# Macaron network: expert feed-forward stages around linear and softmax attention

A Trainium2 kernel in raw Bass, and a series of changes to it. Each change is traced through the code, then its result is given.

The kernel walks STAGES on every engine: two ffn0 stages around linear attention, then two ffn1 stages around softmax attention, each beginning with a layer norm of X on the vector engine and a transpose into XNT. An expert stage scatters token rows into the DRAM buffer sx by indirect DMA, loads them into XS, multiplies them by the expert weights, stores EO to sy, and gathers the rows back into YG to be added to X. Linear attention uses a scan along the sequence. Softmax attention follows a shared plan of steps with score slots in PS and ring buffers in ARENA, which the expert, linear and softmax stages carve up differently. The engines are ordered only by explicit semaphores, and link() makes the vector engine wait for one of its own instructions.

## The inputs

The reference program's inputs, by name, type and shape:

~~~text
L0_attn_x: float32 [2, 1024, 128]
L0_attn_Wq: float32 [128, 128]
L0_attn_Wk: float32 [128, 128]
L0_attn_Wv: float32 [128, 128]
L0_attn_Wo: float32 [128, 128]
L0_attn_Wg: float32 [16, 128]
L0_attn_bg: float32 [16]
L0_ffn_Wr: float32 [128, 8]
L0_ffn_br: float32 [8]
L0_ffn_W1: float32 [8, 128, 128]
L0_ffn_b1: float32 [8, 128]
L0_ffn_W2: float32 [8, 128, 128]
L0_ffn_b2: float32 [8, 128]
L1_attn_Wq: float32 [128, 128]
L1_attn_bq: float32 [128]
L1_attn_Wk: float32 [128, 128]
L1_attn_bk: float32 [128]
L1_attn_Wv: float32 [128, 128]
L1_attn_bv: float32 [128]
L1_attn_gamma: float32 [128]
L1_attn_beta: float32 [128]
L1_ffn_Wr: float32 [128, 8]
L1_ffn_W1: float32 [8, 128, 512]
L1_ffn_b1: float32 [8, 512]
L1_ffn_W2: float32 [8, 512, 128]
L1_ffn_b2: float32 [8, 128]
~~~

## The kernel

This version passes the check below. Parts that the changes do not touch are left out, as marked.

~~~python
from contextlib import ExitStack
import concourse.bass as bass
from concourse import mybir
ALU = mybir.AluOpType
ACT = mybir.ActivationFunctionType
AX = mybir.AxisListType
F32 = mybir.dt.float32
BF16 = mybir.dt.bfloat16
U32 = mybir.dt.uint32
I32 = mybir.dt.int32
P = 128
B, S = 2, 1024
N = B * S
T = N // P
TB = S // P
E = 8
CAP = N // E
F1 = 512
FB = F1 // P
NT = T + E - 1
H, DH = 16, 8
EPS = 1e-5
QSCALE = DH ** -0.5
BIG = 65536.0
WB = F1 + FB * P + FB
NG = H // 4
GR = B * NG
PAIRS = 9
KQ = PAIRS * DH
MR = 96
Q3R = 3
DR = 12
NPT = 8
COLS = {}
# ... lines 35 to 46 left out
NCOL = _columns()
EARLY = COLS["f0_w1"][0]
FFN0 = COLS["a0_wq"][0]
def head_of(group, g):
    u, ab = (group % NG) // 2, group % 2
    return 8 * u + 2 * g + ab
# ... lines 53 to 89 left out
def macaron_kernel(nc, x_in, params, f1_pack, f1_b2, out):
    with ExitStack() as ctx:
        def sb(name, shape, dt=F32):
            return ctx.enter_context(nc.sbuf_tensor(name, shape, dt))
        def sem(name):
            return ctx.enter_context(nc.semaphore(name))
        X = sb("X", [P, T, P])
        XN = sb("XN", [P, T, P])
        XNT = sb("XNT", [P, N])
        C = sb("C", [P, NCOL])
        TRI = sb("TRI", [P, P], BF16)
        ONES = sb("ONES", [P, P], BF16)
        ONE1 = sb("ONE1", [1, P])
        IDB = sb("IDB", [P, P], BF16)
        STATS = sb("STATS", [P, T, 6])
        MV = sb("MV", [P, T, 2])
        RSTD = sb("RSTD", [P, T])
        ZERO = sb("ZERO", [P, P])
        LG = sb("LG", [P, T, E])
        LMAX = sb("LMAX", [P, T])
        EX = sb("EX", [P, T, E])
        SUM = sb("SUM", [P, T])
        GATE = sb("GATE", [P, T])
        HIT = sb("HIT", [P, T * E])
        NTH = sb("NTH", [P, T * E])
        MASK = sb("MASK", [P, E, T])
        MASKB = sb("MASKB", [P, E * T], BF16)
        INCL = sb("INCL", [P, E * T])
        POS = sb("POS", [P, E * T])
        PRD = sb("PRD", [P, E, T])
        SLOT = sb("SLOT", [P, T])
        PLACE = sb("PLACE", [P, T])
        KEPT = sb("KEPT", [P, T])
        SCAT = sb("SCAT", [P, T])
        GATH = sb("GATH", [P, T])
        EFF = sb("EFF", [P, T])
        CMP = sb("CMP", [P, E, T])
        TILES = sb("TILES", [P, E])
        ENDS = sb("ENDS", [P, E])
        BASE = sb("BASE", [P, E])
        CMP2 = sb("CMP2", [P, NT, E])
        OWNER = sb("OWNER", [P, NT])
        OWNERI = sb("OWNERI", [P, NT], I32)
        SCATI = sb("SCATI", [P, T], U32)
        GATHI = sb("GATHI", [P, T], U32)
        ARENA = sb("ARENA", [P, 32768])
        class Carve:
            def __init__(self):
                self.at = 0
            def __call__(self, *shape):
                size = 1
                for s in shape:
                    size *= s
                a = ARENA[:, self.at:self.at + size]
                self.at += size
                assert self.at <= 32768
                return a
            def bf(self, size):
                a = ARENA[:, self.at:self.at + size // 2].bitcast(BF16)
                self.at += size // 2
                assert self.at <= 32768
                return a
        m = Carve()
        XG = m(T * P).rearrange("p (t d) -> p t d", t=T)
        YG = m(T * P).rearrange("p (t d) -> p t d", t=T)
        XS = m(NT * P).rearrange("p (t d) -> p t d", t=NT)
        XST = m(NT * P)
        EO = m(NT * P).rearrange("p (t d) -> p t d", t=NT)
        HB = m(2 * F1).rearrange("p (r f) -> p r f", r=2)
        HG = m(2 * F1).rearrange("p (r f) -> p r f", r=2)
        WR = 3
        WT = m(WR * WB).rearrange("p (r w) -> p r w", r=WR)
        B2R = m(WR * P).rearrange("p (r w) -> p r w", r=WR)
        m = Carve()
        KT = m(N)
        QT = m(N)
        GT = m(N)
        RL = m(2 * 512).rearrange("p (r n) -> p r n", r=2)
        MN = m(2 * 512).rearrange("p (r n) -> p r n", r=2)
        EXQ = m(2 * 512).rearrange("p (r n) -> p r n", r=2)
        KV = m(2 * S).rearrange("p (r n) -> p r n", r=2)
        ST = m(2 * S).rearrange("p (r n) -> p r n", r=2)
        QS = m(2 * S).rearrange("p (r n) -> p r n", r=2)
        m = Carve()
        Q3 = m.bf(Q3R * 4 * S).rearrange("p (r g n) -> p r g n", r=Q3R, g=4)
        K3 = m.bf(Q3R * 4 * S).rearrange("p (r g n) -> p r g n", r=Q3R, g=4)
        PT = m(NPT * S).rearrange("p (r n) -> p r n", r=NPT)
        V9 = m(T * H * 9).rearrange("p (t h j) -> p t h j", t=T, h=H)
        ZT = m(2 * S).rearrange("p (r n) -> p r n", r=2)
        D32 = m(DR * TB * 32).rearrange("p (h i c) -> p h i c", h=DR, i=TB)
        NM = m(4 * TB).rearrange("p (r i) -> p r i", r=4)
        NMR = m(4 * TB).rearrange("p (r i) -> p r i", r=4)
        M3 = m.bf(4 * 3 * TB).rearrange("p (r c) -> p r c", r=4)
        MT = m.bf(4 * P).rearrange("p (r c) -> p r c", r=4)
        RD = m(32).rearrange("p (c g) -> p c g", g=4)
        free = m.at
        m.at = free
        assert m.at <= 32768, m.at
        Z = YGZ = XG_Z = None
        PS0 = 2 * (Q3R * 4 * S // 2)
        sp0 = ARENA[:, PS0:PS0 + NPT * S]
        QF = sp0[:, 0:N]
        RF = sp0[:, N:2 * N]
        PART = sp0[:, 2 * N:2 * N + 3 * N // 2].bitcast(BF16).rearrange("p (a n) -> p a n", a=3)
        Z = XNT[:, :].rearrange("p (t d) -> p t d", t=T)
        PS = ctx.enter_context(nc.psum_tensor("PS", [P, 8, 512], F32))
        sx = nc.dram_tensor("slots_x", [NT * P, P], F32, kind="Internal").ap()
        sy = nc.dram_tensor("slots_y", [NT * P, P], F32, kind="Internal").ap()
        qd = nc.dram_tensor("q_parts", [3, P, N], BF16, kind="Internal").ap()
        kd = nc.dram_tensor("k_parts", [3, P, N], BF16, kind="Internal").ap()
        def col(name, k=None, n=None):
            at, width = COLS[name]
            if k is None:
                return C[:, at:at + width]
            return C[:, at + k:at + k + n]
        x_loaded = sem("x_loaded")
        early_loaded = sem("early_loaded")
        ffn0_loaded = sem("ffn0_loaded")
        rest_loaded = sem("rest_loaded")
        consts_made = sem("consts_made")
        one_made = sem("one_made")
        zero_made = sem("zero_made")
        zeroed = sem("zeroed")
        dve_step = sem("dve_step")
        pool_step = sem("pool_step")
        act_step = sem("act_step")
        var_ready = sem("var_ready")
        std_ready = sem("std_ready")
        xn_ready = sem("xn_ready")
        xt_turned = sem("xt_turned")
        xt_copied = sem("xt_copied")
        logits_done = sem("logits_done")
        lg_ready = sem("lg_ready")
# ... lines 223 to 238 left out
        w_loaded = [sem(f"w_loaded{k}") for k in range(3)]
        gathered = [sem(f"gathered{k}") for k in range(T)]
        x_updated = sem("x_updated")
        g_done = sem("g_done")
# ... lines 243 to 284 left out
        STAGES = (("ffn0", 0, 0), ("lin", 1, None), ("ffn0", 2, 1), ("ffn1", 3, 2), ("soft", 4, None), ("ffn1", 5, 3))
        def tiles_of(kind):
            return T if kind == "ffn0" else NT
        def chunks_of(kind):
            n = tiles_of(kind)
            return [(a, min(a + 4, n)) for a in range(0, n, 4)]
        def before(k, per0, per1):
            return min(k, 2) * per0 + max(k - 2, 0) * per1
# ... lines 293 to 295 left out
        def chunk_list(j):
            w = P * (j + 1)
            return [(0, min(w, 512))] + ([(512, w)] if w > 512 else [])
# ... lines 299 to 306 left out
        def last_chunk(mm, g):
            return chunk_number[(mm, g, len(chunk_list(mm % TB)) - 1)]
        def head_number(hh):
            G, g = divmod(hh, 4)
            return G // NG, head_of(G, g)
        block = ctx.enter_context(nc.Block())
        @block.sync
        def _(sp):
# ... lines 315 to 322 left out
            def moe(kind, k):
                sp.wait_ge(scattered, 16 * T * (k + 1))
                for c, (a, b) in enumerate(chunks_of(kind)):
                    sp.dma_start(XS[:, a:b, :], sx_rows[:, a:b, :]).then_inc(xs_loaded[c], 16)
                if kind == "ffn1":
                    sp.wait_ge(owner_ready, k - 1)
                    for i in range(NT):
                        n = (k - 2) * NT + i
                        if n >= WR:
                            sp.wait_ge(eo_done, before(k, E, NT) + i - WR + 1 if i >= WR else before(k, E, NT))
                        e = sp.value_load(OWNERI[0:1, i:i + 1], min_val=0, max_val=E - 1)
                        sp.dma_start(WT[:, n % WR, :], f1_pack[bass.ds(e, 1), :, :].rearrange("a p w -> p (a w)")
                                     ).then_inc(w_loaded[n % WR], 16)
                        sp.dma_start(B2R[0:1, n % WR, :], f1_b2[bass.ds(e, 1), :]).then_inc(w_loaded[n % WR], 16)
                        if i >= 2:
                            store(kind, k, i - 2)
                    store(kind, k, NT - 2)
                    store(kind, k, NT - 1)
                else:
                    for e in range(E):
                        store(kind, k, e)
            def store(kind, k, i):
                sp.wait_ge(eo_copied, before(k, E, NT) + i + 1)
                a, b = (2 * i, 2 * i + 2) if kind == "ffn0" else (i, i + 1)
                sp.dma_start(sy_rows[:, a:b, :], EO[:, a:b, :]).then_inc(eo_stored, 16)
            def soft():
# ... lines 349 to 352 left out
                sp.wait_ge(parts_stored, 96)
                sp.wait_ge(ring_zeroed, 3)
                def load_group(G):
                    b, ring = G // NG, G % Q3R
# ... lines 357 to 366 left out
                for x in plan:
                    if x[0] == "M":
                        hh = x[1]
                        G, g = divmod(hh, 4)
                        sp.wait_ge(m_copied, hh + 1)
                        for r in range(3):
                            sp.dma_start(Q3[MR + r:MR + r + 1, G % Q3R, g, :].rearrange("o (i n) -> o i n", i=TB),
                                         MT[r * TB:(r + 1) * TB, hh % 4, :]).then_inc(m_rows[hh % 4], 16)
                    if x[0] == "V" and x[1] % TB == TB - 1:
                        G = x[1] // TB
# ... lines 377 to 389 left out
        def _(pe):
            ident = col("ident")
            def norm_turned(ln):
                for c in range(T // 4):
                    pe.wait_ge(xn_ready, T * ln + 4 * c + 4)
                    if 4 * ln + c >= 2:
                        pe.wait_ge(xt_copied, 4 * ln + c - 1)
                    for t in range(4 * c, 4 * c + 4):
                        i = nc.tensor.transpose(PS[:, c % 2, (t % 4) * P:(t % 4 + 1) * P], XN[:, t, :], ident)
                    i.then_inc(xt_turned, 1)
            def moe(kind, ln, k):
# ... lines 401 to 412 left out
                def turn(c):
                    a, b = chunks[c]
                    pe.wait_ge(xs_loaded[c], 16 * (k + 1 if c < 4 else k - 1))
                    if c >= 2:
                        pe.wait_ge(xs_copied, nb + c - 1)
                    for t in range(a, b):
                        i = nc.tensor.transpose(PS[:, c % 2, (t - a) * P:(t - a + 1) * P], XS[:, t, :], ident)
                    i.then_inc(xs_turned, 1)
# ... lines 421 to 423 left out
                    def up(e):
                        pe.wait_ge(xs_copied, nb + e // 2 + 1)
                        if e >= 2:
                            pe.wait_ge(hid_active, base + e - 1)
                        nc.tensor.matmul(PS[:, 4 + e % 2, 0:CAP], w1[:, e * P:(e + 1) * P],
                                         XST[:, e * CAP:(e + 1) * CAP], start=True, stop=True).then_inc(hid_done, 1)
# ... lines 430 to 459 left out
                def down1(i):
# ... lines 461 to 465 left out
                    for f in range(FB):
                        nc.tensor.matmul(o, HG[:, i % 2, f * P:(f + 1) * P],
                                         WT[:, n % WR, F1 + f * P:F1 + (f + 1) * P], start=(f == 0), stop=False)
                    nc.tensor.matmul(o, ONE1[:, :], B2R[0:1, n % WR, :], start=False, stop=True).then_inc(eo_done, 1)
                turn(0)
                turn(1)
# ... lines 472 to 478 left out
            def linear(ln):
                pe.wait_ge(xt_copied, 4 * ln + 4)
                pe.wait_ge(rest_loaded, 16)
                for c in range(4):
                    i = nc.tensor.matmul(PS[:, c, :], col("a0_wg"), XNT[:, c * 512:(c + 1) * 512],
                                         start=True, stop=True)
                    i.then_inc(g_done, 1)
                for n in range(8):
                    w, c = n % 2, n // 2
                    if n >= 4:
                        pe.wait_ge(qk_ready, n - 3)
                    nc.tensor.matmul(PS[:, 4 + n % 4, :], col(("a0_wk", "a0_wq")[w]),
                                     XNT[:, c * 512:(c + 1) * 512], start=True, stop=True).then_inc(qk_done, 1)
                pe.wait_ge(g_ready, 4)
                pe.wait_ge(qk_ready, 8)
                def values(n):
                    b, j = divmod(n, DH)
                    if n >= 2:
                        pe.wait_ge(kv_done, n - 1)
                    for c in range(2):
                        i = nc.tensor.matmul(PS[:, 2 * (n % 2) + c, :], col("a0_wv", j * P, P),
                                             XNT[:, b * S + c * 512:b * S + (c + 1) * 512], start=True, stop=True)
                    i.then_inc(v_done, 1)
                def project(n):
                    b, j = divmod(n, DH)
                    pe.wait_ge(qs_done, n + 1)
                    for t in range(TB):
                        i = nc.tensor.matmul(PS[:, 4 + 2 * b + t // 4, (t % 4) * P:(t % 4 + 1) * P],
                                             QS[:, n % 2, t * P:(t + 1) * P], col("a0_wo", j * P, P),
                                             start=(j == 0 and t % 4 == 0), stop=(j == DH - 1),
                                             skip_group_check=True)
                    i.then_inc(lin_used, 1)
                values(0)
                values(1)
                for n in range(B * DH):
                    project(n)
                    if n + 2 < B * DH:
                        values(n + 2)
            def soft(ln):
                pe.wait_ge(xt_copied, 4 * ln + 4)
                for n in range(8):
                    w, c = n // 4, n % 4
                    if n >= 4:
                        pe.wait_ge(qf_done, n - 3)
                    nc.tensor.matmul(PS[:, n % 4, :], col(("a1_wq", "a1_wk")[w]),
                                     XNT[:, c * 512:(c + 1) * 512], start=True, stop=True).then_inc(proj_done, 1)
                for c in range(4):
# ... lines 526 to 528 left out
                    i.then_inc(vproj_done, 1)
                pe.wait_ge(qf_done, 8)
                pe.wait_ge(v9_ready, 4)
                def wait_slot(n):
# ... lines 533 to 535 left out
                    if kind == "A":
                        pe.wait_ge(a_exp, k * TB + i + 1)
                    elif kind == "M":
                        pe.wait_ge(m_copied, k + 1)
                    else:
                        pe.wait_ge(z_scaled, 2 * k + i + 1)
                for x in plan:
                    kind, k, i = x
# ... lines 544 to 567 left out
                    elif kind == "B":
# ... lines 569 to 571 left out
                        for c, (lo, hi) in enumerate(chunk_list(j)):
                            n = chunk_number[(k, i, c)]
                            if n >= 2:
                                pe.wait_ge(b_exp, n - 1)
                            nc.tensor.matmul(PS[:, 4 + n % 2, 0:hi - lo], K3[0:MR + 3, G % Q3R, i, j * P:(j + 1) * P],
                                             Q3[0:MR + 3, G % Q3R, i, lo:hi], start=True, stop=True
                                             ).then_inc(b_scores, 1)
                    else:
                        G, j = divmod(k, TB)
                        if j == 0:
                            if G >= 1:
                                pe.wait_ge(z_copied, 2 * G)
                            pe.wait_ge(a_exp, TB * 4 * (G + 1))
                            for q in range(TB):
                                for g in range(4):
                                    nc.tensor.matmul(PS[32 * g:32 * g + 32, 6 + q // 4, (q % 4) * P:(q % 4 + 1) * P],
                                                     D32[:, (4 * G + g) % DR, q, :], ident, start=(q % 4 == 0),
                                                     stop=False, skip_group_check=True)
                        pe.wait_ge(b_masked, 4 * (k + 1))
                        pe.wait_ge(b_exp, last_chunk(k, 3) + 1)
                        parts = [(lo, min(hi, P * j), 9) for lo, hi in chunk_list(j) if lo < P * j]
                        parts.append((P * j, P * (j + 1), 8))
                        for lo, hi, width in parts:
                            for g in range(4):
                                b, h = head_number(4 * G + g)
                                ins = nc.tensor.matmul(PS[32 * g:32 * g + width, 6 + lo // 512, lo % 512:lo % 512 + hi - lo],
                                                       V9[:, b * TB + j, h, 0:width],
                                                       PT[:, (4 * k + g) % NPT, lo:hi],
                                                       start=False, stop=(j == TB - 1), skip_group_check=True)
                        ins.then_inc(pv_done, 1)
            pe.wait_ge(early_loaded, 16)
            pe.wait_ge(consts_made, 3)
            pe.wait_ge(one_made, 1)
            for kind, ln, k in STAGES:
                norm_turned(ln)
                if kind == "ffn0":
                    pe.wait_ge(ffn0_loaded, 16)
                if kind in ("ffn0", "ffn1"):
                    moe(kind, ln, k)
                elif kind == "lin":
                    linear(ln)
                else:
                    soft(ln)
        @block.scalar
        def _(act):
            def std(n):
                act.wait_ge(var_ready, n + 1)
                nc.scalar.activation(RSTD[:, :], RSTD[:, :], ACT.Sqrt).then_inc(std_ready, 1)
            def norm_turned(ln):
                for c in range(T // 4):
                    act.wait_ge(xt_turned, 4 * ln + c + 1)
                    nc.scalar.copy(XNT[:, c * 512:(c + 1) * 512], PS[:, c % 2, :]).then_inc(xt_copied, 1)
            def moe(kind, k):
                act.wait_ge(lg_ready, k + 1)
                nc.scalar.activation(EX[:, :, :], LG[:, :, :], ACT.Exp).then_inc(ex_ready, 1)
                chunks = chunks_of(kind)
                nb = before(k, len(chunks_of("ffn0")), len(chunks_of("ffn1")))
                def copy_turned(c):
                    a, b = chunks[c]
                    act.wait_ge(xs_turned, nb + c + 1)
                    nc.scalar.copy(XST[:, a * P:b * P], PS[:, c % 2, 0:(b - a) * P]).then_inc(xs_copied, 1)
                copy_turned(0)
                copy_turned(1)
                base = before(k, E, NT)
                if kind == "ffn0":
                    for e in range(E):
                        if e % 2 == 0 and e // 2 + 2 < len(chunks):
                            copy_turned(e // 2 + 2)
                        act.wait_ge(hid_done, base + e + 1)
                        if e >= 2:
                            act.wait_ge(eo_done, base + e - 1)
                        nc.scalar.activation(HG[:, e % 2, 0:CAP], PS[:, 4 + e % 2, 0:CAP], ACT.Relu,
                                             bias=col("f0_b1", e, 1)).then_inc(hid_active, 1)
                    return
                for i in range(NT):
                    if i % 4 == 0 and i // 4 + 2 < len(chunks):
                        copy_turned(i // 4 + 2)
                    act.wait_ge(hid_biased, (k - 2) * NT + i + 1)
                    if i >= 2:
                        act.wait_ge(eo_done, base + i - 1)
                    nc.scalar.activation(HG[:, i % 2, :], HB[:, i % 2, :], ACT.Gelu).then_inc(hid_active, 1)
            def linear():
                for c in range(4):
                    act.wait_ge(g_done, c + 1)
                    nc.scalar.activation(GT[:, c * 512:(c + 1) * 512], PS[:, c, :], ACT.Sigmoid,
                                         bias=col("a0_bg")).then_inc(g_ready, 1)
                for n in range(8):
                    w = n % 2
                    scale = (1.0, QSCALE)[w]
                    act.wait_ge(qk_done, n + 1)
                    if n >= 2:
                        act.wait_ge(qk_ready, n - 1)
                    nc.scalar.activation(RL[:, n % 2, :], PS[:, 4 + n % 4, :], ACT.Relu,
                                         scale=scale).then_inc(relu_done, 1)
                    act.wait_ge(min_done, n + 1)
                    nc.scalar.activation(EXQ[:, n % 2, :], MN[:, n % 2, :], ACT.Exp,
                                         scale=scale).then_inc(exq_done, 1)
            def soft():
                for n in range(8):
                    w, c = n // 4, n % 4
                    act.wait_ge(proj_done, n + 1)
                    if w == 1:
                        act.wait_ge(parts_stored, 48)
                    qf = QF[:, c * 512:(c + 1) * 512]
                    first = nc.scalar.activation(qf, PS[:, n % 4, :], ACT.Identity,
                                                 bias=col(("a1_bq", "a1_bk")[w]))
                    if w == 1:
                        first.then_inc(qf_done, 1)
                        continue
                    first.then_inc(act_step, 1)
                    act.wait_ge(act_step, n + 1)
                    nc.scalar.activation(qf, qf, ACT.Copy, scale=S ** -0.5).then_inc(qf_done, 1)
                def a_probs(x):
                    _, hh, i = x
                    slot = 2 * (turn_number[x] % 2)
                    act.wait_ge(a_max, hh * TB + i + 1)
                    if hh >= DR and i == 0:
                        act.wait_ge(pv_done, TB * ((hh - DR) // 4) + 1)
                    w = P * (i + 1)
                    scores = PS[:, slot:slot + 2, :].rearrange("p b n -> p (b n)")[:, 0:w]
                    nc.scalar.activation(
                        scores, scores, ACT.Exp, bias=NM[:, hh % 4, i:i + 1], accum_out=D32[:, hh % DR, i, 8:9]).then_inc(a_exp, 1)
                late = None
                act.wait_ge(ring_zeroed, 3)
                for x in plan:
                    kind, k, i = x
                    if kind in "AMT":
                        if late is not None:
                            a_probs(late)
                            late = None
                        if kind == "A":
                            late = x
                    if kind == "M":
                        act.wait_ge(m_turned, k + 1)
                        if k >= 4:
                            act.wait_ge(m_rows[k % 4], 48 * (k // 4))
                        slot = 2 * (turn_number[x] % 2)
                        nc.scalar.copy(MT[0:3 * TB, k % 4, :], PS[0:3 * TB, slot, 0:P // 2].bitcast(BF16)
                                       ).then_inc(m_copied, 1)
                    elif kind == "B":
                        G, j = divmod(k, TB)
                        for c, (lo, hi) in enumerate(chunk_list(j)):
# ... lines 714 to 717 left out
                            nc.scalar.activation(PT[:, (4 * k + i) % NPT, lo:hi], PS[:, 4 + n % 2, 0:hi - lo],
                                                 ACT.Exp).then_inc(b_exp, 1)
                    elif kind == "V" and k % TB == TB - 1:
                        G = k // TB
# ... lines 722 to 737 left out
        def _(dve):
            steps = [0]
            def link(ins):
                steps[0] += 1
                ins.then_inc(dve_step, 1)
                dve.wait_ge(dve_step, steps[0])
            def norm(src, n):
                for t in range(T):
                    last = nc.vector.bn_stats(STATS[:, t, :], src[:, t, :])
                link(last)
                for t in range(T):
                    last = nc.vector.bn_aggr(MV[:, t, :], STATS[:, t, :])
                link(last)
                nc.vector.tensor_scalar(RSTD[:, :], MV[:, :, 1], EPS, None, ALU.add).then_inc(var_ready, 1)
                dve.wait_ge(std_ready, n + 1)
                link(nc.vector.reciprocal(RSTD[:, :], RSTD[:, :]))
            def normed(ln, n):
                norm(X, n)
                for t in range(T):
                    nc.vector.tensor_scalar(XN[:, t, :], X[:, t, :], MV[:, t, 0:1], RSTD[:, t:t + 1],
                                            ALU.subtract, ALU.mult).then_inc(xn_ready, 1)
            def over_e(a):
                return a.rearrange("p (t e) -> p e t", e=E)
            def moe(kind, k):
# ... lines 762 to 793 left out
                if kind == "ffn0":
# ... lines 795 to 804 left out
                    link(nc.vector.tensor_copy(GATHI[:, :], GATH[:, :]))
                    nc.vector.tensor_copy(SCATI[:, :], SCAT[:, :]).then_inc(index_ready, 1)
                    link(nc.vector.scalar_tensor_tensor(out=EFF[:, :], in0=GATE[:, :], scalar=0.5, in1=KEPT[:, :],
                                                        op0=ALU.mult, op1=ALU.mult))
                else:
# ... lines 810 to 822 left out
                    link(nc.vector.tensor_copy(GATHI[:, :], SLOT[:, :]))
                    nc.vector.tensor_copy(SCATI[:, :], SLOT[:, :]).then_inc(index_ready, 1)
                    link(nc.vector.tensor_tensor(CMP2[:, :, :], col("ti").rearrange("p (i e) -> p i e", e=E),
                                                 ENDS[:, :].unsqueeze(1).to_broadcast([P, NT, E]), ALU.is_ge))
# ... lines 827 to 855 left out
                for t in range(T):
                    dve.wait_ge(gathered[t], 16 * (k + 1))
                    last = nc.vector.scalar_tensor_tensor(out=X[:, t, :], in0=YG[:, t, :], scalar=EFF[:, t:t + 1],
                                                          in1=X[:, t, :], op0=ALU.mult, op1=ALU.add)
                    last.then_inc(x_updated, 1)
                dve.wait_ge(x_updated, T * (k + 1))
            def linear():
                for n in range(8):
                    w, c = n % 2, n // 2
                    dve.wait_ge(qk_done, n + 1)
                    if n >= 2:
                        dve.wait_ge(exq_done, n - 1)
                    dve.wait_ge(relu_done, n + 1)
                    nc.vector.tensor_scalar(MN[:, n % 2, :], PS[:, 4 + n % 4, :], 0.0, None,
                                            ALU.min).then_inc(min_done, 1)
                    dve.wait_ge(exq_done, n + 1)
                    nc.vector.tensor_tensor((KT, QT)[w][:, c * 512:(c + 1) * 512], RL[:, n % 2, :], EXQ[:, n % 2, :],
                                            ALU.add).then_inc(qk_ready, 1)
                dve.wait_ge(qk_ready, 8)
                dve.wait_ge(g_ready, 4)
                for n in range(B * DH):
                    b, j = divmod(n, DH)
                    dve.wait_ge(v_done, n + 1)
                    if n >= 2:
                        dve.wait_ge(state_done, n - 1)
                    ps = PS[:, 2 * (n % 2):2 * (n % 2) + 2, :].rearrange("p c n -> p (c n)")
                    nc.vector.tensor_tensor(KV[:, n % 2, :], KT[:, b * S:(b + 1) * S], ps, ALU.mult
                                            ).then_inc(kv_done, 1)
                    dve.wait_ge(kv_done, n + 1)
                    if n >= 2:
                        dve.wait_ge(qs_done, n - 1)
                    nc.vector.tensor_tensor_scan(ST[:, n % 2, :], GT[:, b * S:(b + 1) * S], KV[:, n % 2, :], 0.0,
                                                 ALU.mult, ALU.add).then_inc(state_done, 1)
                for b in range(B):
                    dve.wait_ge(lin_used, DH * (b + 1))
                    for c in range(2):
                        t = TB * b + 4 * c
                        xt = X[:, t:t + 4, :]
                        last = nc.vector.tensor_tensor(xt, xt, PS[:, 4 + 2 * b + c, :].rearrange("p (t d) -> p t d", t=4),
                                                       ALU.add)
                link(last)
            def soft():
                for w in range(2):
                    dve.wait_ge(qf_done, 4 * w + 4)
                    if w == 1:
                        dve.wait_ge(parts_stored, 48)
                    link(nc.vector.tensor_copy(PART[:, 0, :], QF[:, :]))
                    link(nc.vector.tensor_tensor(RF[:, :], QF[:, :], PART[:, 0, :], ALU.subtract))
                    link(nc.vector.tensor_copy(PART[:, 1, :], RF[:, :]))
                    nc.vector.tensor_tensor(PART[:, 2, :], RF[:, :], PART[:, 1, :], ALU.subtract
# ... lines 906 to 908 left out
                for c in range(4):
                    dve.wait_ge(vproj_done, c + 1)
                    nc.vector.tensor_tensor(
                        V9[:, 4 * c:4 * c + 4, :, 0:DH],
                        PS[:, 4 + c, :].rearrange("p (t h j) -> p t h j", t=4, h=H),
                        col("a1_bv").rearrange("p (h j) -> p h j", h=H).unsqueeze(1).to_broadcast([P, 4, H, DH]),
                        ALU.add).then_inc(v9_ready, 1)
                z_steps = 0
                for x in plan:
                    kind, k, i = x
                    if kind == "A":
                        slot = 2 * (turn_number[x] % 2)
                        dve.wait_ge(a_scores, k * TB + i + 1)
                        if k >= 4 and i == 0:
                            dve.wait_ge(m_split, k - 3)
                            dve.wait_ge(a_exp, (k - 3) * TB)
                        nc.vector.tensor_reduce(NM[:, k % 4, i:i + 1],
                                                PS[:, slot:slot + 2, :].rearrange("p b n -> p (b n)"),
                                                AX.X, ALU.max, negate=True).then_inc(a_max, 1)
                    elif kind == "T":
                        slot = 2 * (turn_number[x] % 2)
                        dve.wait_ge(z_turned, 2 * k + i + 1)
                        tile0 = 4 * k
                        zz = Z[:, tile0:tile0 + 4, 64 * i:64 * i + 64].rearrange("p g (c j) -> p c g j", j=DH)
                        ps = PS[:, slot:slot + 2, :].rearrange("p b (c g w) -> p (b c) g w", g=4, w=32)
                        if 2 * k + i >= 1:
                            dve.wait_ge(z_scaled, 2 * k + i)
                        link(nc.vector.reciprocal(RD[:, :, :], ps[:, :, :, 8]))
                        nc.vector.tensor_tensor(zz, ps[:, :, :, 0:DH],
                                                RD[:, :, :].unsqueeze(3).to_broadcast([P, 8, 4, DH]),
                                                ALU.mult).then_inc(z_scaled, 1)
                dve.wait_ge(z_scaled, GR)
                link(nc.vector.tensor_tensor(Z[:, :, :], Z[:, :, :], XN[:, :, :], ALU.add))
                norm(Z, 5)
                for t in range(T):
                    last = nc.vector.tensor_scalar(Z[:, t, :], Z[:, t, :], MV[:, t, 0:1], RSTD[:, t:t + 1],
                                                   ALU.subtract, ALU.mult)
                link(last)
                link(nc.vector.tensor_tensor(Z[:, :, :], Z[:, :, :],
                                             col("a1_gamma").unsqueeze(1).to_broadcast([P, T, P]), ALU.mult))
                link(nc.vector.tensor_tensor(Z[:, :, :], Z[:, :, :],
                                             col("a1_beta").unsqueeze(1).to_broadcast([P, T, P]), ALU.add))
                link(nc.vector.tensor_tensor(X[:, :, :], X[:, :, :], Z[:, :, :], ALU.add))
            dve.wait_ge(x_loaded, 64)
            first = True
            for kind, ln, k in STAGES:
                normed(ln, ln if ln < 5 else 6)
                if first:
                    dve.wait_ge(early_loaded, 16)
                    nc.vector.tensor_copy(TRI[:, :], col("tri")).then_inc(consts_made, 1)
                    nc.vector.tensor_copy(IDB[:, :], col("ident")).then_inc(consts_made, 1)
                    nc.vector.memset(ONES[:, :], 1.0).then_inc(consts_made, 1)
                    dve.wait_ge(ffn0_loaded, 16)
                    first = False
                if kind in ("ffn0", "ffn1"):
                    moe(kind, k)
                elif kind == "lin":
                    linear()
                else:
                    soft()
        @block.gpsimd
        def _(pool):
            def moe(kind, k):
                pool.wait_ge(index_ready, k + 1)
                src = XG if kind == "ffn0" else XN
                slots = tiles_of(kind) * P
                for t in range(T):
                    if kind == "ffn0":
                        pool.wait_ge(xg_ready, T * k + t + 1)
                    pool.indirect_dma_start(sx[0:slots, :], bass.IndirectOffsetOnAxis(ap=SCATI[:, t:t + 1], axis=0),
                                            src[:, t, :], None, bounds_check=slots - 1, oob_is_err=False
                                            ).then_inc(scattered, 16)
                pool.wait_ge(eo_stored, 16 * before(k + 1, E, NT))
                for t in range(T):
                    pool.indirect_dma_start(YG[:, t, :], None, sy[0:slots, :],
                                            bass.IndirectOffsetOnAxis(ap=GATHI[:, t:t + 1], axis=0),
                                            bounds_check=slots - 1, oob_is_err=False).then_inc(gathered[t], 16)
            def linear():
                pool.wait_ge(qk_ready, 8)
                for n in range(B * DH):
                    b = n // DH
                    pool.wait_ge(state_done, n + 1)
                    if n >= 2:
                        pool.wait_ge(lin_used, n - 1)
                    nc.gpsimd.tensor_tensor(QS[:, n % 2, :], QT[:, b * S:(b + 1) * S], ST[:, n % 2, :], ALU.mult
                                            ).then_inc(qs_done, 1)
            def soft():
                pool.wait_ge(xn_ready, T * 5)
                nc.gpsimd.memset(V9[:, :, :, :], 1.0).then_inc(v9_ones, 1)
                nc.gpsimd.memset(D32[:, :, :, :], 0.0).then_inc(ring_zeroed, 1)
                nc.gpsimd.memset(Q3[:, :, :, :], 0.0).then_inc(ring_zeroed, 1)
                nc.gpsimd.memset(K3[:, :, :, :], 0.0).then_inc(pool_step, 1)
                pool.wait_ge(pool_step, 1)
                nc.gpsimd.memset(K3[MR:P, :, :, :], 1.0).then_inc(ring_zeroed, 1)
                pool.wait_ge(ring_zeroed, 3)
                step = 1
                for x in plan:
                    kind, k, i = x
                    if kind == "M":
                        pool.wait_ge(a_max, (k + 1) * TB)
                        if k >= 4:
                            pool.wait_ge(m_turned, k - 3)
                        nm, rest = NM[:, k % 4, :], NMR[:, k % 4, :]
                        m3 = M3[:, k % 4, :]
                        for ins in range(4):
                            if ins == 0:
                                a = nc.gpsimd.tensor_copy(m3[:, 0:TB], nm)
                            elif ins == 1:
                                a = nc.gpsimd.tensor_tensor(rest, nm, m3[:, 0:TB], ALU.subtract)
                            elif ins == 2:
                                a = nc.gpsimd.tensor_copy(m3[:, TB:2 * TB], rest)
                            else:
                                nc.gpsimd.tensor_tensor(m3[:, 2 * TB:3 * TB], rest, m3[:, TB:2 * TB],
                                                        ALU.subtract).then_inc(m_split, 1)
                                continue
                            step += 1
                            a.then_inc(pool_step, 1)
                            pool.wait_ge(pool_step, step)
                    elif kind == "B":
                        j = k % TB
                        pool.wait_ge(b_exp, last_chunk(k, i) + 1)
                        d = PT[:, (4 * k + i) % NPT, j * P:(j + 1) * P]
                        nc.gpsimd.affine_select(out=d, in_=d, compare_op=ALU.is_ge, fill=0.0, base=0,
                                                pattern=[[-1, P]], channel_multiplier=1).then_inc(b_masked, 1)
            nc.gpsimd.memset(ZERO[:, :], 0.0).then_inc(zero_made, 1)
            nc.gpsimd.memset(ONE1[:, :], 1.0).then_inc(one_made, 1)
            pool.wait_ge(zeroed, 16 * NT)
            for kind, ln, k in STAGES:
                if kind in ("ffn0", "ffn1"):
                    moe(kind, k)
                elif kind == "lin":
                    linear()
                else:
                    soft()
def kernel(**inputs):
    import numpy as np
    import concourse.bacc as _bacc
    from concourse.bass_utils import run_bass_kernel_spmd as _run
# ... lines 1047 to 1049 left out
    def rows(v):
        return np.broadcast_to(v.reshape(1, -1), (P, v.size))
    k, q = np.arange(P)[:, None], np.arange(P)[None, :]
    w1, w2 = g["L1_ffn_W1"], g["L1_ffn_W2"]
    part = {
# ... lines 1055 to 1059 left out
        "f1_wr": g["L1_ffn_Wr"],
        "a0_bg": np.repeat(g["L0_attn_bg"], DH)[:, None],
        "a1_bq": g["L1_attn_bq"][:, None], "a1_bk": g["L1_attn_bk"][:, None],
        "f0_w1": g["L0_ffn_W1"].transpose(1, 0, 2).reshape(P, E * P),
        "f0_w2": g["L0_ffn_W2"].transpose(1, 0, 2).reshape(P, E * P),
        "f0_b2": rows(g["L0_ffn_b2"]),
        "a0_wq": g["L0_attn_Wq"].T, "a0_wk": g["L0_attn_Wk"].T,
        "a0_wg": np.repeat(g["L0_attn_Wg"].T, DH, axis=1),
        "a0_wv": np.repeat(g["L0_attn_Wv"].T.reshape(P, H, DH).transpose(0, 2, 1)[..., None], DH, axis=3).reshape(P, DH * P),
        "a0_wo": np.repeat(g["L0_attn_Wo"].T.reshape(H, 1, DH * P), DH, axis=1).reshape(P, DH * P),
# ... lines 1070 to 1081 left out
    args = [nc.dram_tensor(n, a.shape, F32, kind="ExternalInput").ap() for n, a in arrays.items()]
    args.append(nc.dram_tensor("out_dram", (N, P), F32, kind="ExternalOutput").ap())
# ... lines 1084 to 1087 left out
~~~

## The check

Each version is built for the chip and then run in the instruction-level simulator with its race detector on. The run must end, and the outputs must be finite and agree with the reference within bounds. A version can fail by a data race (a PSUM bank conflict among them), a semaphore race, a deadlock, NaN or inf, wrong values, a read of memory that it has not written, or a refusal by the build. The simulator fills memory that was never written with NaN and refuses most reads of bytes that still belong to an earlier tile.

## Change 1, to the kernel above

~~~diff
--- before.py
+++ after.py
@@ -182,6 +182,7 @@
         M3 = m.bf(4 * 3 * TB).rearrange("p (r c) -> p r c", r=4)
         MT = m.bf(4 * P).rearrange("p (r c) -> p r c", r=4)
         RD = m(32).rearrange("p (c g) -> p c g", g=4)
+        JUNK = m(S)
         free = m.at
         m.at = free
         assert m.at <= 32768, m.at
@@ -207,7 +208,6 @@
         ffn0_loaded = sem("ffn0_loaded")
         rest_loaded = sem("rest_loaded")
         consts_made = sem("consts_made")
-        one_made = sem("one_made")
         zero_made = sem("zero_made")
         zeroed = sem("zeroed")
         dve_step = sem("dve_step")
@@ -601,7 +601,6 @@
                         ins.then_inc(pv_done, 1)
             pe.wait_ge(early_loaded, 16)
             pe.wait_ge(consts_made, 3)
-            pe.wait_ge(one_made, 1)
             for kind, ln, k in STAGES:
                 norm_turned(ln)
                 if kind == "ffn0":
@@ -672,15 +671,16 @@
                     act.wait_ge(proj_done, n + 1)
                     if w == 1:
                         act.wait_ge(parts_stored, 48)
-                    qf = QF[:, c * 512:(c + 1) * 512]
-                    first = nc.scalar.activation(qf, PS[:, n % 4, :], ACT.Identity,
-                                                 bias=col(("a1_bq", "a1_bk")[w]))
-                    if w == 1:
-                        first.then_inc(qf_done, 1)
-                        continue
-                    first.then_inc(act_step, 1)
+                    nc.scalar.activation(QF[:, c * 512:(c + 1) * 512], PS[:, n % 4, :], ACT.Identity,
+                                         bias=col(("a1_bq", "a1_bk")[w])).then_inc(act_step, 1)
                     act.wait_ge(act_step, n + 1)
-                    nc.scalar.activation(qf, qf, ACT.Copy, scale=S ** -0.5).then_inc(qf_done, 1)
+                    if w == 0:
+                        nc.scalar.activation(QF[:, c * 512:(c + 1) * 512], QF[:, c * 512:(c + 1) * 512],
+                                             ACT.Copy, scale=S ** -0.5).then_inc(qf_done, 1)
+                    else:
+                        nc.scalar.activation(JUNK[:, 0:1], QF[:, c * 512:c * 512 + 1], ACT.Copy
+                                             ).then_inc(qf_done, 1)
+                done = 0
                 def a_probs(x):
                     _, hh, i = x
                     slot = 2 * (turn_number[x] % 2)
@@ -688,9 +688,9 @@
                     if hh >= DR and i == 0:
                         act.wait_ge(pv_done, TB * ((hh - DR) // 4) + 1)
                     w = P * (i + 1)
-                    scores = PS[:, slot:slot + 2, :].rearrange("p b n -> p (b n)")[:, 0:w]
                     nc.scalar.activation(
-                        scores, scores, ACT.Exp, bias=NM[:, hh % 4, i:i + 1], accum_out=D32[:, hh % DR, i, 8:9]).then_inc(a_exp, 1)
+                        JUNK[:, 0:w], PS[:, slot:slot + 2, :].rearrange("p b n -> p (b n)")[:, 0:w], ACT.Exp,
+                        bias=NM[:, hh % 4, i:i + 1], accum_out=D32[:, hh % DR, i, 8:9]).then_inc(a_exp, 1)
                 late = None
                 act.wait_ge(ring_zeroed, 3)
                 for x in plan:
@@ -931,8 +931,6 @@
                         tile0 = 4 * k
                         zz = Z[:, tile0:tile0 + 4, 64 * i:64 * i + 64].rearrange("p g (c j) -> p c g j", j=DH)
                         ps = PS[:, slot:slot + 2, :].rearrange("p b (c g w) -> p (b c) g w", g=4, w=32)
-                        if 2 * k + i >= 1:
-                            dve.wait_ge(z_scaled, 2 * k + i)
                         link(nc.vector.reciprocal(RD[:, :, :], ps[:, :, :, 8]))
                         nc.vector.tensor_tensor(zz, ps[:, :, :, 0:DH],
                                                 RD[:, :, :].unsqueeze(3).to_broadcast([P, 8, 4, DH]),
@@ -971,18 +969,17 @@
             def moe(kind, k):
                 pool.wait_ge(index_ready, k + 1)
                 src = XG if kind == "ffn0" else XN
-                slots = tiles_of(kind) * P
                 for t in range(T):
                     if kind == "ffn0":
                         pool.wait_ge(xg_ready, T * k + t + 1)
-                    pool.indirect_dma_start(sx[0:slots, :], bass.IndirectOffsetOnAxis(ap=SCATI[:, t:t + 1], axis=0),
-                                            src[:, t, :], None, bounds_check=slots - 1, oob_is_err=False
+                    pool.indirect_dma_start(sx[:, :], bass.IndirectOffsetOnAxis(ap=SCATI[:, t:t + 1], axis=0),
+                                            src[:, t, :], None, bounds_check=NT * P - 1, oob_is_err=False
                                             ).then_inc(scattered, 16)
                 pool.wait_ge(eo_stored, 16 * before(k + 1, E, NT))
                 for t in range(T):
-                    pool.indirect_dma_start(YG[:, t, :], None, sy[0:slots, :],
+                    pool.indirect_dma_start(YG[:, t, :], None, sy[:, :],
                                             bass.IndirectOffsetOnAxis(ap=GATHI[:, t:t + 1], axis=0),
-                                            bounds_check=slots - 1, oob_is_err=False).then_inc(gathered[t], 16)
+                                            bounds_check=NT * P - 1, oob_is_err=False).then_inc(gathered[t], 16)
             def linear():
                 pool.wait_ge(qk_ready, 8)
                 for n in range(B * DH):
@@ -996,11 +993,10 @@
                 pool.wait_ge(xn_ready, T * 5)
                 nc.gpsimd.memset(V9[:, :, :, :], 1.0).then_inc(v9_ones, 1)
                 nc.gpsimd.memset(D32[:, :, :, :], 0.0).then_inc(ring_zeroed, 1)
-                nc.gpsimd.memset(Q3[:, :, :, :], 0.0).then_inc(ring_zeroed, 1)
-                nc.gpsimd.memset(K3[:, :, :, :], 0.0).then_inc(pool_step, 1)
+                nc.gpsimd.memset(Q3[:, :, :, :], 0.0).then_inc(pool_step, 1)
+                nc.gpsimd.memset(K3[0:MR, :, :, :], 0.0).then_inc(ring_zeroed, 1)
+                nc.gpsimd.memset(K3[MR:P, :, :, :], 1.0).then_inc(ring_zeroed, 1)
                 pool.wait_ge(pool_step, 1)
-                nc.gpsimd.memset(K3[MR:P, :, :, :], 1.0).then_inc(ring_zeroed, 1)
-                pool.wait_ge(ring_zeroed, 3)
                 step = 1
                 for x in plan:
                     kind, k, i = x
@@ -1031,7 +1027,7 @@
                         nc.gpsimd.affine_select(out=d, in_=d, compare_op=ALU.is_ge, fill=0.0, base=0,
                                                 pattern=[[-1, P]], channel_multiplier=1).then_inc(b_masked, 1)
             nc.gpsimd.memset(ZERO[:, :], 0.0).then_inc(zero_made, 1)
-            nc.gpsimd.memset(ONE1[:, :], 1.0).then_inc(one_made, 1)
+            nc.gpsimd.memset(ONE1[:, :], 1.0).then_inc(consts_made, 1)
             pool.wait_ge(zeroed, 16 * NT)
             for kind, ln, k in STAGES:
                 if kind in ("ffn0", "ffn1"):
~~~

The change adds a JUNK scratch for scalar outputs, folds one_made into consts_made, drops a z_scaled wait, widens the indirect DMAs to all of sx and sy, and reorders the Q3 and K3 memsets and their semaphores. Two things are to be checked: whether ring_zeroed at 3 implies that the Q3 memset has finished, and whether consts_made at 3 implies that TRI, IDB, ONES and ONE1 are all written.

Pool queues the memsets as `D32`, `Q3`, `K3[0:MR]`, `K3[MR:P]`. Q3 raises `pool_step`, the other three raise `ring_zeroed`, so a count of 3 needs both K3 memsets, which stand behind Q3. Each Q7 core works first in, first out, and a Pool instruction completes only when all eight cores are done, so `ring_zeroed` at 3 does imply that Q3 is finished.

`consts_made` now has four increments: TRI, IDB and ONES from the vector engine, and `nc.gpsimd.memset(ONE1[:, :], 1.0).then_inc(consts_made, 1)` from Pool. Nothing orders the two producers. `pe.wait_ge(consts_made, 3)` can be met by ONE1, TRI and IDB while ONES is still being written, or by TRI, IDB and ONES without ONE1. A count of 3 therefore does not say which tiles exist.

Further faults, such as unordered writes to JUNK in `a_probs` and the reuse of RD without `z_scaled`, lie in the fifth stage. The ambiguous wait stands before the first stage, so the semaphore race is met first.

Verdict: it fails with a semaphore race.

Result: the version failed with a semaphore race.

~~~text
SemaphoreRace: PE (I-1474) waits for semaphore $104 consts_made >= 3, which can be met by Pool (I-9353) (incremented it to 1), DVE (I-7613) (incremented it to 2), DVE (I-7614) (incremented it to 3) and also by DVE (I-7613) (incremented it to 2), DVE (I-7614) (incremented it to 3), DVE (I-7615) (incremented it to 4): on hardware the wait may pass after either.
~~~

## Change 2, to the kernel above

~~~diff
--- before.py
+++ after.py
@@ -182,6 +182,7 @@
         M3 = m.bf(4 * 3 * TB).rearrange("p (r c) -> p r c", r=4)
         MT = m.bf(4 * P).rearrange("p (r c) -> p r c", r=4)
         RD = m(32).rearrange("p (c g) -> p c g", g=4)
+        JUNK = m(S)
         free = m.at
         m.at = free
         assert m.at <= 32768, m.at
@@ -672,15 +673,16 @@
                     act.wait_ge(proj_done, n + 1)
                     if w == 1:
                         act.wait_ge(parts_stored, 48)
-                    qf = QF[:, c * 512:(c + 1) * 512]
-                    first = nc.scalar.activation(qf, PS[:, n % 4, :], ACT.Identity,
-                                                 bias=col(("a1_bq", "a1_bk")[w]))
-                    if w == 1:
-                        first.then_inc(qf_done, 1)
-                        continue
-                    first.then_inc(act_step, 1)
+                    nc.scalar.activation(QF[:, c * 512:(c + 1) * 512], PS[:, n % 4, :], ACT.Identity,
+                                         bias=col(("a1_bq", "a1_bk")[w])).then_inc(act_step, 1)
                     act.wait_ge(act_step, n + 1)
-                    nc.scalar.activation(qf, qf, ACT.Copy, scale=S ** -0.5).then_inc(qf_done, 1)
+                    if w == 0:
+                        nc.scalar.activation(QF[:, c * 512:(c + 1) * 512], QF[:, c * 512:(c + 1) * 512],
+                                             ACT.Copy, scale=S ** -0.5).then_inc(qf_done, 1)
+                    else:
+                        nc.scalar.activation(JUNK[:, 0:1], QF[:, c * 512:c * 512 + 1], ACT.Copy
+                                             ).then_inc(qf_done, 1)
+                done = 0
                 def a_probs(x):
                     _, hh, i = x
                     slot = 2 * (turn_number[x] % 2)
@@ -688,9 +690,9 @@
                     if hh >= DR and i == 0:
                         act.wait_ge(pv_done, TB * ((hh - DR) // 4) + 1)
                     w = P * (i + 1)
-                    scores = PS[:, slot:slot + 2, :].rearrange("p b n -> p (b n)")[:, 0:w]
                     nc.scalar.activation(
-                        scores, scores, ACT.Exp, bias=NM[:, hh % 4, i:i + 1], accum_out=D32[:, hh % DR, i, 8:9]).then_inc(a_exp, 1)
+                        JUNK[:, 0:w], PS[:, slot:slot + 2, :].rearrange("p b n -> p (b n)")[:, 0:w], ACT.Exp,
+                        bias=NM[:, hh % 4, i:i + 1], accum_out=D32[:, hh % DR, i, 8:9]).then_inc(a_exp, 1)
                 late = None
                 act.wait_ge(ring_zeroed, 3)
                 for x in plan:
~~~

The change adds a JUNK scratch in ARENA, sends the a_probs exponentials there instead of back into PS, and signals qf_done for the K half from a one-column copy into JUNK. Two things are to be checked: whether successive scalar writes to the same JUNK columns are ordered as the check requires, and whether qf_done from that copy implies that the whole QF chunk is written.

`JUNK = m(S)` is one buffer, and each `a_probs` call writes `JUNK[:, 0:w]` with `w = P * (i + 1)`. For head 0 the call with i = 0 writes columns 0 to 127 and the call with i = 1 writes columns 0 to 255. The second waits on `a_max` at 2; the `pv_done` wait applies only at i = 0, from hh = 12. That count comes from the vector engine's second `tensor_reduce`, which follows `a_scores` and reads scores in the other PS pair, since `slot = 2 * (turn_number[x] % 2)`. The first exponential reports through `a_exp` at 1, and the reduce waits on `a_exp` only from k = 4. Both activations write columns 0 to 127 with no completion wait between them, so the check finds a data race. The diff gives JUNK no reader, so a chip would lose no value; the detector's rule is what breaks.

The K half is ordered: the Identity raises `act_step`, `act.wait_ge(act_step, n + 1)` follows, and only then the copy raises `qf_done`, with the whole 512-column chunk written.

Verdict: it fails with a data race.

Result: the version failed with a data race.

~~~text
RaceCondition: Single-core race (core 0)
WRITE(ARENA) without proper synchronization with prior op WRITE(ARENA) which is Activation instruction #118, but this WRITE is only synchronized with Activation instructions through #117.
Prior Instruction I-5794 : ACT Activation wait:S[a_max]>=1 out=[dt.float32@ARENA_set+28304:[[32768, 128], [1, 128]], dt.float32@ARENA_set+24840:[[32768, 128], [1, 1]]] in=[dt.float32@PS_set:[[4096, 128], [1, 128]], dt.float32@ARENA_set+27904:[[32768, 128], [1, 1]], 1, 0] func=ActivationFunctionType.Exp  update:S[a_exp]++1
[cut]
~~~

## Change 3, to the kernel above

~~~diff
--- before.py
+++ after.py
@@ -975,8 +975,8 @@
                 for t in range(T):
                     if kind == "ffn0":
                         pool.wait_ge(xg_ready, T * k + t + 1)
-                    pool.indirect_dma_start(sx[0:slots, :], bass.IndirectOffsetOnAxis(ap=SCATI[:, t:t + 1], axis=0),
-                                            src[:, t, :], None, bounds_check=slots - 1, oob_is_err=False
+                    pool.indirect_dma_start(sx[:, :], bass.IndirectOffsetOnAxis(ap=SCATI[:, t:t + 1], axis=0),
+                                            src[:, t, :], None, bounds_check=NT * P - 1, oob_is_err=False
                                             ).then_inc(scattered, 16)
                 pool.wait_ge(eo_stored, 16 * before(k + 1, E, NT))
                 for t in range(T):
~~~

The change makes the indirect scatter address all of sx, with a bound of NT*P - 1, in both kinds of expert stage. Two things are to be checked: whether the SCATI value of a token dropped in ffn0 exceeds the new bound, and whether the widened write to sx is ordered against the initial zeroing and the loads into XS.

In ffn0 the old bound was 16 * 128 - 1 = 2047 and the new one is 23 * 128 - 1 = 2943. An index up to 2047 is written under both, and one above 2943, such as any near `BIG = 65536.0`, is skipped under both. Only 2048 to 2943 would differ, and such a write lands past tile 15, while `chunks_of("ffn0")` loads tiles 0 to 15 alone. An ffn1 stage loads all 23 tiles, but there `GATHI` and `SCATI` are both copies of `SLOT`, so it gathers only slots it has itself scattered. The value of a dropped token in this kernel is `BIG` plus its SLOT, so it is skipped under both.

Before any stage Pool waits for `zeroed` at 16 * 23 = 368, the full count of 23 DMAs. Within a stage `sp.wait_ge(scattered, 16 * T * (k + 1))` holds the XS loads until all 16 scatters have landed. Before the next scatter Pool has waited on `eo_stored` for every store of the previous stage, and these stores come from the loaded XS tiles. The wider write meets no unordered access.

Verdict: it passes the check.

Result: the version passed the check.

## Change 4, to the kernel above

~~~diff
--- before.py
+++ after.py
@@ -182,6 +182,7 @@
         M3 = m.bf(4 * 3 * TB).rearrange("p (r c) -> p r c", r=4)
         MT = m.bf(4 * P).rearrange("p (r c) -> p r c", r=4)
         RD = m(32).rearrange("p (c g) -> p c g", g=4)
+        JUNK = m(S)
         free = m.at
         m.at = free
         assert m.at <= 32768, m.at
@@ -672,15 +673,16 @@
                     act.wait_ge(proj_done, n + 1)
                     if w == 1:
                         act.wait_ge(parts_stored, 48)
-                    qf = QF[:, c * 512:(c + 1) * 512]
-                    first = nc.scalar.activation(qf, PS[:, n % 4, :], ACT.Identity,
-                                                 bias=col(("a1_bq", "a1_bk")[w]))
-                    if w == 1:
-                        first.then_inc(qf_done, 1)
-                        continue
-                    first.then_inc(act_step, 1)
+                    nc.scalar.activation(QF[:, c * 512:(c + 1) * 512], PS[:, n % 4, :], ACT.Identity,
+                                         bias=col(("a1_bq", "a1_bk")[w])).then_inc(act_step, 1)
                     act.wait_ge(act_step, n + 1)
-                    nc.scalar.activation(qf, qf, ACT.Copy, scale=S ** -0.5).then_inc(qf_done, 1)
+                    if w == 0:
+                        nc.scalar.activation(QF[:, c * 512:(c + 1) * 512], QF[:, c * 512:(c + 1) * 512],
+                                             ACT.Copy, scale=S ** -0.5).then_inc(qf_done, 1)
+                    else:
+                        nc.scalar.activation(JUNK[:, 0:1], QF[:, c * 512:c * 512 + 1], ACT.Copy
+                                             ).then_inc(qf_done, 1)
+                done = 0
                 def a_probs(x):
                     _, hh, i = x
                     slot = 2 * (turn_number[x] % 2)
~~~

The change adds a JUNK scratch in ARENA and, for the K half of the projection, signals qf_done from a one-column copy of QF into JUNK after an act_step wait. Two things are to be checked: whether qf_done from that copy implies that the whole QF chunk is written, and whether the repeated writes to JUNK[:, 0:1] are ordered and touch no live buffer.

For n = 4 to 7 the Identity activation writes a 512-column chunk of QF and raises `act_step`. All eight trips now raise it once, so `act.wait_ge(act_step, n + 1)` is met exactly when the Identity of trip n has completed. The copy into JUNK issues after that wait and alone raises `qf_done`. The vector engine reads QF after `dve.wait_ge(qf_done, 4 * w + 4)`, which is 8 for the K half, so all four chunks are then written.

The copies write `JUNK[:, 0:1]` four times. Between copy n and copy n + 1 stands the Identity of trip n + 1, queued behind copy n, and the wait for its `act_step`. The Trainium skill's page "TensorE: Matmul & The Clock Gate" calls the ScalarE queue strict FIFO, so that completion covers the earlier copy. In the soft carve RD ends at column 28304, so JUNK occupies 28304 to 29327 and the assert at 32768 holds. The expert carve ends at 18444, the linear one at 15360, and PART at 19456, so no live buffer is touched.

Verdict: it passes the check.

Result: the version passed the check.
